# A change to a kernel

A Trainium2 kernel in raw Bass. Each change is traced through the code before it is run; then its result is given, and at the end why.

## The inputs

From the reference program:

~~~python
kernel_name = 'mk_perceiver_d1_seqx_r8_8704a6'
~~~

The reference program's inputs, by name, type and shape:

~~~text
x: float32 [1, 64, 256]
ctx_2048: float32 [1, 6272, 256]
L0_xattn_Wq: float32 [256, 256]
L0_xattn_Wk: float32 [256, 256]
L0_xattn_Wv: float32 [256, 256]
L0_attn_wq_codes: float32 [256, 2048]
L0_attn_wq_scales: float32 [8, 2048]
L0_attn_bq: float32 [2048]
L0_attn_wk_codes: float32 [256, 2048]
L0_attn_wk_scales: float32 [8, 2048]
L0_attn_bk: float32 [2048]
L0_attn_wv_codes: float32 [256, 2048]
L0_attn_wv_scales: float32 [8, 2048]
L0_attn_bv: float32 [2048]
L0_attn_wo_codes: float32 [2048, 256]
L0_attn_wo_scales: float32 [64, 256]
L0_attn_bo: float32 [256]
L0_ffn_gate_w: float32 [8, 256]
L0_ffn_gate_bias: float32 [8]
L0_ffn_shared_gw: float32 [704, 256]
L0_ffn_shared_dw: float32 [256, 352]
L0_ffn_up_w: float32 [8, 352, 256]
L0_ffn_down_w: float32 [8, 256, 176]
~~~

## The kernel

This version passes the check below. Parts that the changes do not touch are left out, as marked.

~~~python
from contextlib import ExitStack
import concourse.bass as bass
from concourse import mybir
F32 = mybir.dt.float32
F32R = mybir.dt.float32r
F16 = mybir.dt.float16
U32 = mybir.dt.uint32
ACT = mybir.ActivationFunctionType
ALU = mybir.AluOpType
AX_X = mybir.AxisListType.X
P = 128
N = 64
D = 256
DC = D // P
M = 6272
T = M // P
XH, XD = 32, 8
PAIRS = XH // 2
TERMS = 3
ROWS = TERMS * XD
RT = P // 4
KC = XH * RT // P
RG = P // RT
VW = 2 * XD + 1
CT = 32
CG = P // CT
HALF = N * XH // 2
SH, SD = 16, 128
HJ = SH // 2
HB = HJ // 2
FEAT = SH * SD
QB = 32
WS = 1024
RING = 4
NSL = DC * FEAT // WS
NB = D // QB
NQKV = 3 * NSL
UNITS = 4 * NSL
EARLY, LATE = 3, 14
# ... lines 40 to 54 stand in the diff
    def __init__(self, i, c):
        self.i, self.c = i, c
    def ahead(self, k):
        return Tile(self.i, self.c + k)
    def exists(self):
        return self.i is not None or 0 <= self.c < T
    def slot(self, n):
        return self.c % n
    def count(self, per=1, plus=0):
        at = per * self.c + plus
# ... lines 65 to 78 stand in the diff
    for c in range(LOOP1, LAST + 1):
        body(Tile(None, c))
def wait(engine, semaphore, count):
    if count is not None:
        engine.wait_ge(semaphore, count)
def perceiver(nc, x, ctx_t, xwq, xwkv, codes, scales, wo_scales, qkv_bias, bo, gate_w, gate_bias,
              up_w, down_w, eye, expert_ids, out):
    with ExitStack() as stack:
        def sb(name, shape, dt=F32):
            return stack.enter_context(nc.sbuf_tensor(name, shape, dt))
# ... lines 89 to 91 left out
        def ready(name):
            if name not in once:
                once[name] = sem(name)
            return once[name]
# ... lines 96 to 99 left out
        eps_rms = sb("eps_rms", [P, 1])
        x_sb = sb("x_sb", [N, D])
        wq_sb = sb("wq_sb", [P, DC, D])
        wkv_f = sb("wkv_f", [P, DC, 2 * D])
        wkv_hi = sb("wkv_hi", [P, DC, 2 * D], F32R)
        wkv_lo = sb("wkv_lo", [P, DC, 2 * D], F32R)
        w_all = sb("w_all", [P, 4 * NSL, WS])
        s_ring = sb("s_ring", [P, RING, WS // DC])
        bias_t = sb("bias_t", [SD, 3, SH])
        bo_sb = sb("bo_sb", [N, D])
# ... lines 110 to 132 stand in the diff
        mv = sb("mv", [N, 2])
        rs = sb("rs", [N, 4])
        q_f = sb("q_f", [N, D])
        q_sq = sb("q_sq", [N, D])
        q_ss = sb("q_ss", [N, 3, XH])
        q_n = sb("q_n", [N, D])
        q_room = sb("q_room", [N, XH, RT], F16)
        o_sb = sb("o_sb", [P, CG * P])
        o_den = sb("o_den", [N, 2, PAIRS])
        o_cat = sb("o_cat", [N, PAIRS, 2, XD])
        x1 = sb("x1", [N, D])
        x1b, x2 = q_f, q_sq
        qk_sb = room[:, 0:FEAT].rearrange("p (w s n) -> p w s n", w=2, s=2)
        v_tok = room[:, FEAT:FEAT + 1024]
        pT = room[:, 3072:3584].rearrange("p (i m) -> p i m", m=P)
# ... lines 148 to 160 left out
        g_m1 = sb("g_m1", [P, E])
        g_m = sb("g_m", [P, E])
        g_w = sb("g_w", [P, E])
        g_sum = sb("g_sum", [P, 2])
        g_we = sb("g_we", [P, E // 2])
# ... lines 166 to 172 stand in the diff
        ps_qkT = [[ps[:, 6, :], ps[:, 0, :]], [ps[:, 7, :], ps[:, 1, :]]]
        ps_v = [ps[:, 4, :], ps[:, 5, :]]
        ps_s = [ps[:, 2 + s, 0:2 * P] for s in range(2)]
        ps_pT = [ps[:, 6 + s, 0:2 * P] for s in range(2)]
        ps_oTh = [[ps[:, 2 * s + b, 0:HB * N].rearrange("p (j n) -> p j n", n=N) for b in range(2)] for s in range(2)]
        ps_wo, ps_down = ps[:, 7, 0:D], ps[:, 6, 0:D]
        ctx_in = [sem(f"ctx_in{k}") for k in range(4)]
        ctx_hi_done, ctx_lo_done = sem("ctx_hi_done"), sem("ctx_lo_done")
        kv_mm, sq_done, ss_done = sem("kv_mm"), sem("sq_done"), sem("ss_done")
        ln_done, r_done, kn_done = sem("ln_done"), sem("r_done"), sem("kn_done")
        k1_done, k2_done, v_done = sem("k1_done"), sem("k2_done"), sem("v_done")
        keys_in = [sem(f"keys_in{k}") for k in range(4)]
        scores_mm, exp_done, pv_done = sem("scores_mm"), sem("exp_done"), sem("pv_done")
        unit_in = [sem(f"unit_in{u}") for u in range(UNITS)]
        unit_done = sem("unit_done")
        qk_mm, v_mm, q_out, k_out, v_out = sem("qk_mm"), sem("v_mm"), sem("q_out"), sem("k_out"), sem("v_out")
# ... lines 189 to 197 left out
        def key_part(tile, a):
            return key_parts(tile)[:, :, a, :]
        block = stack.enter_context(nc.Block())
        @block.sync
        def _(sp):
            sp.dma_start(x_sb[:], x).then_inc(ready("x_in"), 16)
            sp.dma_start(wkv_f[:, 1], xwkv[:, 1]).then_inc(ready("wkv_in1"), 16)
            def load(t):
                if t >= 4:
                    sp.wait_ge(ctx_hi_done, t - 3)
                    sp.wait_ge(ctx_lo_done, t - 3)
                sp.dma_start(ctx_f[:, t % 4], ctx_t[t]).then_inc(ctx_in[t % 4], 16)
            def turn(t):
                sp.wait_ge(k2_done, t + 1)
                if t >= 4:
                    sp.wait_ge(scores_mm, t - 3)
                rows = k12[:, t % 4].rearrange("p h w -> p (h w)")
                sp.dma_start_transpose(kT[:, t % 4], rows).then_inc(keys_in[t % 4], 16)
            def load_codes(u, half):
                cols = slice(half * 512, (half + 1) * 512)
                sp.dma_start(w_all[:, u, cols], codes[:, u, cols]).then_inc(unit_in[u], 16)
            def load_scales(u):
                if u < NQKV:
                    if u >= RING:
                        sp.wait_ge(unit_done, u - RING + 1)
                    sp.dma_start(s_ring[:, u % RING], scales[u].unsqueeze(0).to_broadcast(
                        [P // NB, NB, 512])).then_inc(unit_in[u], 16)
                else:
                    k = DC * (u % 2)
                    sp.wait_ge(unit_done, u - 1 if u >= LATE else NQKV - RING + k + DC)
# ... lines 228 to 241 stand in the diff
                if EARLY <= u < LATE and piece == 2:
                    load_scales(u)
# ... lines 244 to 271 stand in the diff
        @block.gpsimd
        def _(pool):
            pool.memset(zeros[:], 0.0).then_inc(ready("zeros"), 1)
            pool.memset(q_room[:, :, ROWS:RT], 0.0).then_inc(ready("pads"), 1)
            pool.memset(k12[:, :, :, ROWS:RT], 0.0).then_inc(ready("pads"), 1)
            pool.memset(v_sb[:, :, :, VW - 1], 1.0).then_inc(ready("v_ones"), 1)
            pool.wait_ge(ready("eye_in"), 16)
            nc.gpsimd.tensor_copy(ident16[:], ident[:]).then_inc(ready("ident16"), 1)
            def dequantise(u, piece):
                if piece == 0:
                    pool.wait_ge(unit_in[u], 3 * 16)
                w = w_all[:, u].rearrange("p (c n) -> p c n", c=DC)
                if u < NQKV:
                    scale = s_ring[:, u % RING].unsqueeze(1).to_broadcast([P, DC, WS // DC])
                else:
                    scale = s_ring[:, DC * (u % 2):DC * (u % 2) + DC]
                lo, hi = THIRDS[piece]
# ... lines 289 to 308 stand in the diff
            for u in range(LATE, UNITS):
                for piece in range(len(THIRDS)):
                    dequantise(u, piece)
        def layernorm_act(act, name):
            act.wait_ge(ready(name + "_stats"), 2)
            nc.scalar.activation(rs[:, 0:1], mv[:, 1:2], ACT.Ln, bias=eps_ln[0:N]).then_inc(ready(name + "_ln"), 1)
            act.wait_ge(ready(name + "_ln"), 1)
            nc.scalar.activation(rs[:, 1:2], rs[:, 0:1], ACT.Exp, scale=-0.5).then_inc(ready(name + "_r"), 1)
        @block.scalar
        def _(act):
# ... lines 319 to 321 left out
            act.dma_start(ctx_f[:, 0], ctx_t[0]).then_inc(ctx_in[0], 16)
            act.wait_ge(ready("eps_set"), 2)
            layernorm_act(act, "ln1")
            def rounded_weights(c):
                act.wait_ge(ready(f"wkv_in{c}"), 16)
                nc.scalar.activation(wkv_hi[:, c], wkv_f[:, c], ACT.Copy).then_inc(ready(f"wkv_hi{c}"), 1)
            rounded_weights(0)
            act.wait_ge(ctx_in[0], 16)
            nc.scalar.activation(ctx_hi[:, 0], ctx_f[:, 0], ACT.Copy).then_inc(ctx_hi_done, 1)
            rounded_weights(1)
            def queries_copied():
                act.wait_ge(ready("q_mm"), 1)
                nc.scalar.activation(q_f[:], ps[0:N, 0, 0:D], ACT.Copy).then_inc(ready("q_copied"), 1)
                act.wait_ge(ready("q_copied"), 1)
                nc.scalar.activation(q_sq[:], q_f[:], ACT.Square).then_inc(ready("q_sq"), 1)
            def queries_rms():
                act.wait_ge(ready("q_ss"), 1)
                nc.scalar.activation(q_ss[:, 1], q_ss[:, 0], ACT.Ln, bias=eps_rms[0:N],
# ... lines 340 to 373 stand in the diff
                nc.scalar.activation(qk_sb[:, 0, s], ps_qk[0][s], ACT.Copy).then_inc(q_out, 1)
                act.wait_ge(qk_mm, 2 * s + 2)
                nc.scalar.activation(qk_sb[:, 1, s], ps_qk[1][s], ACT.Copy).then_inc(k_out, 1)
            for s in range(2):
                pairs = slice(2 * s, 2 * s + 2)
                act.wait_ge(att_shifted, s + 1)
                nc.scalar.activation(s_p[:, pairs], s_p[:, pairs], ACT.Exp, scale=float(SD) ** -0.5).then_inc(att_exp, 1)
                act.wait_ge(v_mm, s + 1)
                nc.scalar.activation(v_tok[:, s * 512:(s + 1) * 512], ps_v[s], ACT.Copy).then_inc(v_out, 1)
                act.wait_ge(pT_mm, s + 1)
                nc.scalar.activation(pT[:, pairs], ps_pT[s].rearrange("p (i m) -> p i m", m=P),
                                     ACT.Copy).then_inc(pT_out, 1)
            layernorm_act(act, "ln3")
            act.wait_ge(ready("gate_mm"), 1)
            nc.scalar.activation(g_sc[:], ps[:, 6, 0:E], ACT.Sigmoid).then_inc(ready("gate_scores"), 1)
            def hidden_out(r):
                act.wait_ge(hT_mm, r + 1)
                nc.scalar.activation(heT[:, r], ps[0:HC, r, 0:2 * P].rearrange("p (s m) -> p s m", s=2),
                                     ACT.Copy).then_inc(hT_out, 1)
            for r in range(NR):
                act.wait_ge(up_mm, r + 1)
                nc.scalar.activation(sig[:, r], ps[:, r, 0:H], ACT.Sigmoid).then_inc(sig_done, 1)
# ... lines 396 to 399 left out
        def layernorm_dve(dve, name, src):
# ... lines 401 to 409 left out
            nc.vector.tensor_scalar(rs[:, 3:4], rs[:, 2:3], rs[:, 1:2], rs[:, 1:2], ALU.mult,
                                    ALU.mult).then_inc(newton, 1)
            dve.wait_ge(newton, 2)
            nc.vector.tensor_scalar(rs[:, 2:3], rs[:, 3:4], -0.5, 1.5, ALU.mult, ALU.add).then_inc(newton, 1)
            dve.wait_ge(newton, 3)
            nc.vector.tensor_scalar(rs[:, 3:4], rs[:, 2:3], rs[:, 1:2], None, ALU.mult).then_inc(newton, 1)
            dve.wait_ge(newton, 4)
            nc.vector.tensor_scalar(h_sb[:].rearrange("p (c r b) -> p b c r", c=DC, b=NB),
                                    src.rearrange("p (b c r) -> p b c r", b=NB, c=DC), mv[:, 0:1], rs[:, 3:4],
                                    ALU.subtract, ALU.mult).then_inc(ready(name + "_h"), 1)
        @block.vector
        def _(dve):
            nc.vector.memset(eps_ln[:], LN_EPS).then_inc(ready("eps_set"), 1)
# ... lines 423 to 435 stand in the diff
                nc.vector.tensor_reduce(q_ss[:, 0], q_sq[:].rearrange("p (h d) -> p h d", d=XD), AX_X,
                                        ALU.add).then_inc(ready("q_ss"), 1)
            def queries_split():
                dve.wait_ge(ready("q_r"), 1)
                nc.vector.scalar_tensor_tensor(
                    qn, q_f[:].rearrange("p (h d) -> p h d", d=XD), float(XD) ** -0.5,
                    q_ss[:, 2].unsqueeze(2).to_broadcast([N, XH, XD]), ALU.mult, ALU.mult).then_inc(
                    ready("q_n"), 1)
                dve.wait_ge(ready("q_n"), 1)
                for a in (0, 2):
                    nc.vector.tensor_copy(q_parts[:, :, a, :], qn).then_inc(ready("q_parts"), 1)
                dve.wait_ge(ready("q_parts"), 2)
                nc.vector.tensor_tensor(q_parts[:, :, 1, :], qn, q_parts[:, :, 0, :],
                                        ALU.subtract).then_inc(ready("q_parts"), 1)
            def queries_placed():
# ... lines 451 to 510 stand in the diff
            dve.wait_ge(ready("o_den"), 1)
            for h in range(2):
                nc.vector.tensor_tensor(
                    o_cat[:, :, h, :].rearrange("p (c f) d -> p f c d", f=2),
                    ps_oT[:, h, :, h * XD:(h + 1) * XD].rearrange("p (f c) d -> p f c d", f=2),
                    o_den[:, h].rearrange("p (f c) -> p f c", f=2).unsqueeze(3).to_broadcast([N, 2, KC, XD]),
                    ALU.mult).then_inc(ready("o_cat"), 1)
# ... lines 518 to 525 left out
            nc.vector.tensor_copy(hT[:], ps[:, 5, 0:DC * N].rearrange("p (c n) -> p c n", c=DC)).then_inc(
# ... lines 527 to 534 left out
            def shifted(s):
# ... lines 536 to 540 left out
                nc.vector.tensor_tensor(s_p[:, pairs], sc, s_max[:, pairs].unsqueeze(3).to_broadcast([P, 2, 2, N]),
                                        ALU.subtract).then_inc(att_shifted, 1)
# ... lines 543 to 614 left out
        def _(pe):
            def transpose_h(name):
                pe.wait_ge(ready(name + "_h"), 1)
                for c in range(DC):
                    last = nc.tensor.transpose(ps[:, 5, c * N:(c + 1) * N], h_sb[:, c * P:(c + 1) * P],
                                               ident[0:N, 0:N])
                last.then_inc(ready(name + "_hT_mm"), 1)
            def keep_busy(n, bank=3):
                for _ in range(n):
                    nc.tensor.matmul(ps[:, bank, :], zeros[:, 0:P], zeros[:], start=True, stop=True, skip_group_check=True)
            def contract(dst, rhs, **flags):
                for c in range(DC):
                    last = nc.tensor.matmul(dst, hT[:, c, :], rhs(c), start=(c == 0), stop=(c == DC - 1))
# ... lines 628 to 633 left out
            def queries_mm():
                pe.wait_ge(ready("wq_in"), 16)
                pe.wait_ge(ready("ln1_hT"), 1)
                contract(ps[0:N, 0, 0:D], lambda c: wq_sb[:, c, :]).then_inc(ready("q_mm"), 1)
            def queries_turned():
                pe.wait_ge(ready("q_parts"), 3)
                pe.wait_ge(ready("ident16"), 1)
                pe.wait_ge(ready("pads"), 2)
                flat = q_room[:].rearrange("p r w -> p (r w)")
                for c in range(KC):
                    last = nc.tensor.transpose(ps[:, 1, :].bitcast(F16)[:, c * N:(c + 1) * N],
                                               flat[:, c * P:(c + 1) * P], ident16[0:N, 0:N])
                last.then_inc(ready("qT_mm"), 1)
            def scores(t):
                if t.i is None and t.c == 0:
# ... lines 649 to 697 stand in the diff
                    at = g * P + h * N
                    last = nc.tensor.transpose(ps[0:N, h, g * P:(g + 1) * P], o_sb[:, at:at + N], ident[:])
            last.then_inc(ready("oT_cross"), 1)
            keep_busy(16)
# ... lines 702 to 708 stand in the diff
                                                w_all[:, 3 * (2 * b + s) + w, c * 512:(c + 1) * 512],
                                                start=(c == 0), stop=(c == DC - 1), skip_group_check=True)
                return last
            def turn_heads(w, s, copied, done):
                pe.wait_ge(copied, s + 1)
                for j in range(HB):
                    last = nc.tensor.transpose(ps_qkT[w][s][:, j * P:(j + 1) * P],
                                               qk_sb[:, w, s, j * SD:(j + 1) * SD], ident[:])
                last.then_inc(done, 1)
            def attend(s):
                pe.wait_ge(biased, 2 * s + 2)
                for j in range(s * HB, (s + 1) * HB):
                    a, i = j % 2, j // 2 % 2
                    for b in range(2):
                        at = (2 * i + b) * N
                        last = nc.tensor.matmul(ps_s[s][a * N:(a + 1) * N, at:at + N], qkT[:, 0, j, b],
                                                qkT[:, 1, j, b], start=True, stop=True, skip_group_check=True)
                last.then_inc(att_mm, 1)
            def turn_probs(s):
                pe.wait_ge(att_p, s + 1)
                for i in range(2):
                    last = nc.tensor.transpose(ps_pT[s][:, i * P:(i + 1) * P],
                                               s_p[:, 2 * s + i].rearrange("p b k -> p (b k)"), ident[:])
                last.then_inc(pT_mm, 1)
            def weigh(s):
                pe.wait_ge(v_out, s + 1)
                pe.wait_ge(pT_out, s + 1)
                for j in range(s * HB, (s + 1) * HB):
                    a, i = j % 2, j // 2
                    for b in range(2):
                        last = nc.tensor.matmul(ps_oTh[s][b][:, j % HB], v_tok[b * N:(b + 1) * N, j * SD:(j + 1) * SD],
                                                pT[b * N:(b + 1) * N, i, a * N:(a + 1) * N], start=True, stop=True,
                                                skip_group_check=True)
                last.then_inc(oT_mm, 1)
            wo = w_all[:, NQKV:].rearrange("p s (h n) -> p (s h) n", n=D)
            def join_heads(s):
                pe.wait_ge(oT_out, 2 * s + 2)
                for j in range(s * HB, (s + 1) * HB):
                    for b in range(2):
# ... lines 748 to 767 stand in the diff
            pe.wait_ge(pT_out, 2)
            pe.wait_ge(unit_done, UNITS)
            join_heads(0)
            join_heads(1).then_inc(ready("wo_mm"), 1)
            keep_busy(13)
            transpose_h("ln3")
            pe.wait_ge(ready("ln3_hT"), 1)
            for a in range(2):
                for c in range(DC):
                    last = nc.tensor.matmul(ps[a * N:(a + 1) * N, 6, 0:E], hT[:, c, :], gate_sb[:, c, :],
                                            start=(c == 0), stop=(c == DC - 1), skip_group_check=True)
            last.then_inc(ready("gate_mm"), 1)
            pe.wait_ge(ready("up_in"), NR * 16)
            def go_up(r):
                for c in range(DC):
                    for a in range(2):
                        last = nc.tensor.matmul(ps[a * N:(a + 1) * N, r, 0:2 * H], hT[:, c, :], up_sb[:, c, r, a],
                                                start=(c == 0), stop=(c == DC - 1), skip_group_check=True)
                last.then_inc(up_mm, 1)
            def turn_hidden(r):
                pe.wait_ge(hid_done, r + 1)
                for s in range(2):
                    last = nc.tensor.transpose(ps[0:HC, r, s * P:(s + 1) * P], hid[:, r, s * HC:(s + 1) * HC], ident[:])
                last.then_inc(hT_mm, 1)
            def go_down(r):
                pe.wait_ge(hT_out, r + 1)
                for s in range(2):
                    for a in range(2):
                        last = nc.tensor.matmul(ps_down[a * N:(a + 1) * N], heT[:, r, s, a * N:(a + 1) * N],
# ... lines 797 to 869 left out
~~~

## The check

Each version is built for the chip and then run in the instruction-level simulator with its race detector on. The run must end, and the outputs must be finite and agree with the reference within bounds. A version can fail by a data race, a semaphore race, a deadlock, NaN or inf, wrong values, a read of memory that it has not written, or a refusal by the build. The simulator fills memory that was never written with NaN and refuses most reads of bytes that still belong to an earlier tile. The race detector takes semaphore waits and drains, with what follows from them, as order. Queue order serves between TensorE's matmuls and transposes, except in the row-tile case below; on another engine it does not order a compute instruction's write after an earlier compute instruction's read, whatever the distance. It also counts as data races, when nothing orders them, two engines on one PSUM bank and 32-partition quadrant, reads included; two matmuls from different row tiles of one tiling mode into one bank and quadrant; and two Pool instructions in which different Q7 cores both read or both write the same 16 partitions, the cores being counted from each operand's start partition. A wait on an engine's compute instruction covers its earlier compute instructions. Most reads of SBUF or PSUM bytes last written under another tensor's name are refused, padding included.

## Change 1, to the kernel above

~~~diff
--- before.py
+++ after.py
@@ -40,15 +40,16 @@
 E, TOPK, H, HS = 8, 2, 176, 352
 HC = H // 2
 NR = E // 2 + 1
-U = 8
-PROJ, KV, TR, PV = 5, 4, 3, -1
-FIRST, LAST = -(PROJ + 1), T - PV
-HEAD = KV
-LOOP0 = 1 - PV
-ITERS = (T - PROJ - 1 - LOOP0) // U
+U = 12
+SPLIT, PROJ, KEYS = 7, 5, 4
+FIRST, LAST = -1, T
+HEAD = 4
+LOOP0 = 3
+ITERS = (T - SPLIT - LOOP0) // U
 LOOP1 = LOOP0 + ITERS * U
-LAG = 7
-DEQ_AT = [3 * u + 3 * max(0, u - NQKV + 1) for u in range(LATE)]
+BANKS, VALUES, PROBS = 3, 12, 3
+LOADED = 10
+DEQ_AT = [2 + 3 * u + (1, 2)[u - NQKV] if u >= NQKV else 2 + 3 * u for u in range(LATE)]
 THIRDS = ((0, 172), (172, 344), (344, 512))
 LN_EPS, RMS_EPS = 1e-5, 1e-6
 class Tile:
@@ -65,14 +66,21 @@
         if self.i is None:
             return at if at > 0 else None
         return self.i * (U * per) + at
+    def is_odd(self):
+        return self.c % 2 == 1
+    def batch(self, plus=0):
+        if self.i is None and self.c < 2:
+            return self.c + 1 + plus if self.c + 1 + plus > 0 else None
+        at = self.c // 2 + 2 + plus
+        if self.i is None:
+            return at if at > 0 else None
+        return self.i * (U // 2) + at
     def landed(self):
         n = (self.c // 4 + 1) * 16
         return n if self.i is None else self.i * (16 * U // 4) + n
-def steps(engine, body, after):
+def steps(engine, body):
     for c in range(FIRST, LOOP0):
         body(Tile(None, c))
-        if c in after:
-            after[c]()
     with engine.Fori(0, ITERS) as i:
         for j in range(U):
             body(Tile(i, LOOP0 + j))
@@ -110,23 +118,23 @@
         gate_sb = sb("gate_sb", [P, DC, E])
         gb_sb = sb("gb_sb", [P, E])
         up_sb = sb("up_sb", [P, DC, NR, 2, 2 * H])
-        dn_sb = sb("dn_sb", [HC, NR, 2, 2, D])
         ctx_f = sb("ctx_f", [P, 4, DC, P])
         ctx_hi = sb("ctx_hi", [P, 2, DC, P], F32R)
         ctx_lo = sb("ctx_lo", [P, 2, DC, P], F32R)
         k_sq = sb("k_sq", [P, 2, D])
-        k_ss = sb("k_ss", [P, 2, XH])
-        k_ln = sb("k_ln", [P, 2, XH])
-        k_r = sb("k_r", [P, 2, XH])
+        k_ss = sb("k_ss", [P, 2, 2, XH])
+        k_ln = sb("k_ln", [P, 2, 2, XH])
+        k_r = sb("k_r", [P, 2, 2, XH])
         k_n = sb("k_n", [P, 2, D])
         k12 = sb("k12", [P, 4, XH, RT], F16)
-        v_flat = sb("v_flat", [P, 8 * PAIRS * VW])
-        v_sb = v_flat[:].rearrange("p (s r v) -> p s r v", s=8, r=PAIRS)
+        late = sb("late", [P, NR * 4 * D])
+        dn_sb = late[0:HC, :].rearrange("p (r a s d) -> p r a s d", r=NR, a=2, s=2)
+        v_sb = late[:, 0:VALUES * PAIRS * VW].rearrange("p (s r v) -> p s r v", s=VALUES, r=PAIRS)
         kT = sb("kT", [P, 4, KC, P], F16)
         qT = sb("qT", [P, KC, N], F16)
         zeros = sb("zeros", [P, 512], F16)
-        room = sb("room", [P, 4 * HALF])
-        probs = room[:, 0:4 * HALF].rearrange("p (s g n) -> p s g n", s=2, g=RG)
+        room = sb("room", [P, PROBS * 2 * HALF])
+        probs = room[:].rearrange("p (s g n) -> p s g n", s=PROBS, g=RG)
         h_sb = sb("h_sb", [N, D])
         hT = sb("hT", [P, DC, N])
         bn = sb("bn", [N, 6])
@@ -166,7 +174,7 @@
         sig, act_g, hid = (room[:, k * NR * H:(k + 1) * NR * H].rearrange("p (r n) -> p r n", n=H) for k in range(3))
         heT = room[0:HC, 3 * NR * H:3 * NR * H + 2 * NR * P].rearrange("p (r s m) -> p r s m", r=NR, s=2)
         ps = stack.enter_context(nc.psum_tensor("ps", [P, 8, 512], F32))
-        ps_kv = [ps[:, 4, :], ps[:, 5, :]]
+        ps_kv = [ps[:, 4, :], ps[:, 5, :], ps[:, 7, :]]
         ps_o = ps[:, 6, :]
         ps_oT = ps[0:N, 0:2, :].rearrange("p s (r v) -> p s r v", v=CT)
         ps_qk = [[ps[:, 0, :], ps[:, 2, :]], [ps[:, 1, :], ps[:, 3, :]]]
@@ -228,14 +236,12 @@
                     sp.dma_start(s_ring[:, k:k + DC].rearrange("p c n -> p (c n)"),
                                  wo_scales[u - NQKV].unsqueeze(0).to_broadcast(
                                      [QB, P // QB, WS])).then_inc(unit_in[u], 16)
-            def load_early(t):
-                u = t - (LAG - EARLY)
-                if u >= 0:
-                    for half in range(2):
-                        load_codes(u, half)
-                    load_scales(u)
-            def load_piece(t):
-                u, piece = divmod(t - LAG, 4)
+            def load_unit(u):
+                for half in range(2):
+                    load_codes(u, half)
+                load_scales(u)
+            def load_piece(p):
+                u, piece = divmod(p, 4)
                 u += EARLY
                 if EARLY <= u < LATE and piece < 2:
                     load_codes(u, piece)
@@ -244,28 +250,41 @@
                 if u < EARLY + len(small) and piece == 3:
                     dst, src = small[u - EARLY]
                     sp.dma_start(dst, src).then_inc(ready("small_in"), 16)
-            def load_round(r):
+            def load_up(r):
                 sp.dma_start(up_sb[:, :, r], up_w[:, :, r]).then_inc(ready("up_in"), 16)
+            def load_down(r):
                 sp.dma_start(dn_sb[:, r], down_w[:, r]).then_inc(ready("down_in"), 16)
             small = ((bias_t[:], qkv_bias), (bo_sb[:], bo.to_broadcast([N, D])), (gate_sb[:], gate_w),
                      (gb_sb[:], gate_bias.to_broadcast([P, E])), (iota[:], expert_ids))
             sp.dma_start(wq_sb[:], xwq).then_inc(ready("wq_in"), 16)
-            load(1)
-            for t in range(2, T + LAG):
-                if t >= LAG:
-                    turn(t - LAG)
-                if t < T:
-                    load(t)
-                if t < LAG:
-                    load_early(t)
-                else:
-                    load_piece(t)
+            for t in range(1, 5):
+                load(t)
+            load_unit(0)
+            load(5)
+            load(6)
+            turn(0)
+            load_unit(1)
+            load(7)
+            load(8)
+            turn(1)
+            load_unit(2)
+            turn(2)
+            turn(3)
+            for a in range(-1, T - PROJ, 2):
+                for k in range(2):
+                    if a + LOADED + k < T:
+                        load(a + LOADED + k)
+                    load_piece(a + 1 + k)
+                for k in range(2):
+                    if a + PROJ + k < T:
+                        turn(a + PROJ + k)
             for u in range(LATE, UNITS):
-                for half in range(2):
-                    load_codes(u, half)
-                load_scales(u)
+                load_unit(u)
             for r in range(NR):
-                load_round(r)
+                load_up(r)
+            sp.wait_ge(pv_done, T)
+            for r in range(NR):
+                load_down(r)
             sp.wait_ge(ready("y"), 1)
             sp.dma_start(out, x_sb[:]).then_inc(ready("out_written"), 16)
             sp.wait_ge(ready("out_written"), 16)
@@ -289,20 +308,32 @@
                 done = nc.gpsimd.tensor_tensor(w[:, :, lo:hi], w[:, :, lo:hi], scale[:, :, lo:hi], ALU.mult)
                 if piece == len(THIRDS) - 1:
                     done.then_inc(unit_done, 1)
+            def context_low(k):
+                t = Tile(None, k)
+                pool.wait_ge(ctx_hi_done, k + 1)
+                nc.gpsimd.tensor_tensor(ctx_lo[:, t.slot(2)], ctx_f[:, t.slot(4)],
+                                        ctx_hi[:, t.slot(2)].bitcast(F32), ALU.subtract).then_inc(ctx_lo_done, 1)
+            def keys_low(k):
+                t = Tile(None, k)
+                pool.wait_ge(k1_done, k + 1)
+                nc.gpsimd.tensor_tensor(key_part(t, 2), k_n[:, t.slot(2)].rearrange("p (h d) -> p h d", d=XD),
+                                        key_part(t, 0), ALU.subtract).then_inc(k2_done, 1)
+            context_low(0)
+            context_low(1)
+            context_low(2)
+            keys_low(0)
+            context_low(3)
+            context_low(4)
+            keys_low(1)
+            context_low(5)
+            keys_low(2)
+            keys_low(3)
             for c in range(FIRST, LAST + 1):
-                t = Tile(None, c)
-                split, keys = t.ahead(PROJ + 1), t.ahead(TR)
-                if split.exists():
-                    wait(pool, ctx_hi_done, split.count(plus=1))
-                    nc.gpsimd.tensor_tensor(ctx_lo[:, split.slot(2)], ctx_f[:, split.slot(4)],
-                                            ctx_hi[:, split.slot(2)].bitcast(F32),
-                                            ALU.subtract).then_inc(ctx_lo_done, 1)
-                if keys.exists():
-                    wait(pool, k1_done, keys.count(plus=1))
-                    nc.gpsimd.tensor_tensor(
-                        key_part(keys, 2),
-                        k_n[:, keys.slot(2)].rearrange("p (h d) -> p h d", d=XD),
-                        key_part(keys, 0), ALU.subtract).then_inc(k2_done, 1)
+                for k in range(2):
+                    if c % 2 == 1 and c + SPLIT + k < T:
+                        context_low(c + SPLIT + k)
+                    if c % 2 == 0 and c + KEYS + k < T:
+                        keys_low(c + KEYS + k)
                 for u, first in enumerate(DEQ_AT):
                     if first <= c < first + len(THIRDS):
                         dequantise(u, c - first)
@@ -340,34 +371,60 @@
                                      scale=1.0 / XD).then_inc(ready("q_ln"), 1)
                 act.wait_ge(ready("q_ln"), 1)
                 nc.scalar.activation(q_ss[:, 2], q_ss[:, 1], ACT.Exp, scale=-0.5).then_inc(ready("q_r"), 1)
-            def exps(t, half):
+            def squares(r):
+                wait(act, kv_mm, r.count(plus=1))
+                wait(act, ss_done, r.count(plus=-1))
+                nc.scalar.activation(k_sq[:, r.slot(2)], ps_kv[r.slot(BANKS)][:, 0:D], ACT.Square).then_inc(sq_done, 1)
+            def values_first(r):
+                nc.scalar.activation(
+                    v_sb[:, r.slot(VALUES), :, 0:2 * XD],
+                    ps_kv[r.slot(BANKS)][:, D:2 * D].rearrange("p (r v) -> p r v", v=2 * XD),
+                    ACT.Copy).then_inc(v_done, 1)
+            def keys_rms(r, first, last):
+                a = r.slot(4) // 2
+                wait(act, ss_done, r.count(plus=1))
+                nc.scalar.activation(k_ln[:, a, first:last + 1], k_ss[:, a, first:last + 1], ACT.Ln, bias=eps_rms[:],
+                                     scale=1.0 / XD).then_inc(ln_done, 1)
+                wait(act, ln_done, r.batch())
+                wait(act, kn_done, r.count(plus=-3 - last))
+                nc.scalar.activation(k_r[:, a, first:last + 1], k_ln[:, a, first:last + 1], ACT.Exp,
+                                     scale=-0.5).then_inc(r_done, 1)
+            def exps(t):
                 wait(act, scores_mm, t.count(plus=1))
-                wait(act, pv_done, t.count(2, half - 3))
-                banks = slice(2 * half, 2 * half + 2)
-                nc.scalar.activation(probs[:, t.slot(2), banks].rearrange("p g n -> p (g n)"),
-                                     ps[:, banks, :].rearrange("p g n -> p (g n)"), ACT.Exp).then_inc(exp_done, 1)
+                wait(act, pv_done, t.count(plus=1 - PROBS))
+                nc.scalar.activation(probs[:, t.slot(PROBS)].rearrange("p g n -> p (g n)"),
+                                     ps[:, 0:RG, :].rearrange("p g n -> p (g n)"), ACT.Exp).then_inc(exp_done, 1)
+            first = [Tile(None, k) for k in range(HEAD)]
+            squares(first[0])
+            keys_rms(first[0], 0, 0)
+            queries_copied()
+            act.wait_ge(kn_done, 1)
+            values_first(first[0])
+            squares(first[1])
+            values_first(first[1])
+            queries_rms()
+            keys_rms(first[1], 1, 1)
+            squares(first[2])
+            values_first(first[2])
+            squares(first[3])
+            values_first(first[3])
+            keys_rms(first[3], 0, 1)
             def step(t):
-                if t.exists():
-                    exps(t, 0)
-                r = t.ahead(KV)
-                if r.exists():
-                    a = r.slot(2)
-                    wait(act, kv_mm, r.count(plus=1))
-                    wait(act, ss_done, r.count(plus=-1))
-                    nc.scalar.activation(k_sq[:, a], ps_kv[a][:, 0:D], ACT.Square).then_inc(sq_done, 1)
-                if r.i is None and 0 <= r.c < HEAD:
-                    nc.scalar.activation(v_sb[:, r.slot(8), :, 0:2 * XD], ps_kv[r.slot(2)][:, D:2 * D].rearrange("p (r v) -> p r v", v=2 * XD),
-                                         ACT.Copy).then_inc(v_done, 1)
-                if t.exists():
-                    exps(t, 1)
-                if r.exists():
-                    wait(act, ss_done, r.count(plus=1))
-                    nc.scalar.activation(k_ln[:, a], k_ss[:, a], ACT.Ln, bias=eps_rms[:],
-                                         scale=1.0 / XD).then_inc(ln_done, 1)
-                    wait(act, ln_done, r.count(plus=1))
-                    wait(act, kn_done, r.count(plus=-1))
-                    nc.scalar.activation(k_r[:, a], k_ln[:, a], ACT.Exp, scale=-0.5).then_inc(r_done, 1)
-            steps(act, step, {-4: queries_copied, -3: queries_rms})
+                if t.i is None and t.c == FIRST:
+                    exps(t.ahead(1))
+                elif t.exists() and not (t.i is None and t.c == 0):
+                    exps(t)
+                if t.is_odd():
+                    for r in (t.ahead(PROJ), t.ahead(PROJ + 1)):
+                        if r.exists():
+                            squares(r)
+                else:
+                    r = t.ahead(KEYS)
+                    if r.ahead(1).exists():
+                        keys_rms(r.ahead(1), 0, 1)
+                    elif r.exists():
+                        keys_rms(r, 0, 0)
+            steps(act, step)
             layernorm_act(act, "ln2")
             for s in range(2):
                 act.wait_ge(qk_mm, 2 * s + 1)
@@ -423,13 +480,15 @@
             nc.vector.memset(eps_rms[:], RMS_EPS).then_inc(ready("eps_set"), 1)
             dve.wait_ge(ready("x_in"), 16)
             layernorm_dve(dve, "ln1", x_sb[:])
-            for c in range(DC):
+            def weights_low(c):
                 dve.wait_ge(ready(f"wkv_hi{c}"), 1)
                 nc.vector.tensor_tensor(wkv_lo[:, c], wkv_f[:, c], wkv_hi[:, c].bitcast(F32), ALU.subtract).then_inc(
                     ready(f"wkv_lo{c}"), 1)
+            weights_low(0)
             dve.wait_ge(ready("ln1_hT_mm"), 1)
             nc.vector.tensor_copy(hT[:], ps[:, 5, 0:DC * N].rearrange("p (c n) -> p c n", c=DC)).then_inc(
                 ready("ln1_hT"), 1)
+            weights_low(1)
             qn = q_n[:].rearrange("p (h d) -> p h d", d=XD)
             def queries_squared():
                 dve.wait_ge(ready("q_sq"), 1)
@@ -451,60 +510,71 @@
                 dve.wait_ge(ready("qT_mm"), 1)
                 nc.vector.tensor_copy(qT[:], ps[:, 1, :].bitcast(F16)[:, 0:KC * N].rearrange(
                     "p (c n) -> p c n", c=KC)).then_inc(ready("qT"), 1)
-            def split_context(t):
-                split = t.ahead(PROJ + 1)
-                if split.i is None and split.c == 0:
-                    return
-                if split.exists():
-                    a = split.slot(4)
-                    n = (split.c // 4 + 1) * 16
-                    dve.wait_ge(ctx_in[a], n if split.i is None else split.i * (16 * U // 4) + n)
-                    if split.i is None and split.c == 1:
-                        dve.wait_ge(ctx_hi_done, 1)
-                    wait(dve, kv_mm, split.count(plus=-1))
-                    nc.vector.tensor_copy(ctx_hi[:, split.slot(2)], ctx_f[:, a]).then_inc(ctx_hi_done, 1)
+            def split_context(split):
+                a = split.slot(4)
+                dve.wait_ge(ctx_in[a], split.landed())
+                if split.i is None and split.c == 1:
+                    dve.wait_ge(ctx_hi_done, 1)
+                wait(dve, kv_mm, split.count(plus=-1))
+                nc.vector.tensor_copy(ctx_hi[:, split.slot(2)], ctx_f[:, a]).then_inc(ctx_hi_done, 1)
             def keys_summed(r):
                 wait(dve, sq_done, r.count(plus=1))
-                wait(dve, ln_done, r.count(plus=-1))
-                nc.vector.tensor_reduce(k_ss[:, r.slot(2)], k_sq[:, r.slot(2)].rearrange(
+                wait(dve, ln_done, r.batch(-2))
+                nc.vector.tensor_reduce(k_ss[:, r.slot(4) // 2, r.slot(2)], k_sq[:, r.slot(2)].rearrange(
                     "p (h d) -> p h d", d=XD), AX_X, ALU.add).then_inc(ss_done, 1)
             def values_copied(r):
                 wait(dve, kv_mm, r.count(plus=1))
-                wait(dve, pv_done, r.count(2, -10))
+                wait(dve, pv_done, r.count(plus=-SPLIT))
                 if r.i is None and r.c == HEAD:
                     dve.wait_ge(v_done, HEAD)
                 nc.vector.tensor_copy(
-                    v_sb[:, r.slot(8), :, 0:2 * XD],
-                    ps_kv[r.slot(2)][:, D:2 * D].rearrange("p (r v) -> p r v", v=2 * XD)).then_inc(v_done, 1)
+                    v_sb[:, r.slot(VALUES), :, 0:2 * XD],
+                    ps_kv[r.slot(BANKS)][:, D:2 * D].rearrange("p (r v) -> p r v", v=2 * XD)).then_inc(v_done, 1)
             def keys_scaled(r):
                 kn = k_n[:, r.slot(2)].rearrange("p (h d) -> p h d", d=XD)
-                wait(dve, r_done, r.count(plus=1))
+                wait(dve, r_done, r.batch())
                 wait(dve, k2_done, r.count(plus=-1))
                 nc.vector.tensor_tensor(
-                    kn, ps_kv[r.slot(2)][:, 0:D].rearrange("p (h d) -> p h d", d=XD),
-                    k_r[:, r.slot(2)].unsqueeze(2).to_broadcast([P, XH, XD]), ALU.mult).then_inc(kn_done, 1)
+                    kn, ps_kv[r.slot(BANKS)][:, 0:D].rearrange("p (h d) -> p h d", d=XD),
+                    k_r[:, r.slot(4) // 2, r.slot(2)].unsqueeze(2).to_broadcast([P, XH, XD]),
+                    ALU.mult).then_inc(kn_done, 1)
                 wait(dve, kn_done, r.count(plus=1))
                 back = r.ahead(-4)
                 if back.exists():
                     dve.wait_ge(keys_in[back.slot(4)], back.landed())
                 nc.vector.tensor_copy(key_parts(r)[:, :, 0:2, :], kn.unsqueeze(2).to_broadcast(
                     [P, XH, 2, XD])).then_inc(k1_done, 1)
+            first = [Tile(None, k) for k in range(HEAD + 2)]
+            split_context(first[1])
+            keys_summed(first[0])
+            split_context(first[2])
+            keys_scaled(first[0])
+            queries_squared()
+            split_context(first[3])
+            keys_summed(first[1])
+            queries_split()
+            keys_scaled(first[1])
+            split_context(first[4])
+            keys_summed(first[2])
+            queries_placed()
+            split_context(first[5])
+            keys_summed(first[3])
+            keys_scaled(first[2])
+            keys_scaled(first[3])
             def step(t):
-                r = t.ahead(KV)
-                if r.i is None and r.c < HEAD:
-                    if r.exists():
-                        keys_summed(r)
-                    split_context(t)
-                    if r.exists():
-                        keys_scaled(r)
+                if t.is_odd():
+                    for split, r in ((t.ahead(SPLIT), t.ahead(PROJ)), (t.ahead(SPLIT + 1), t.ahead(PROJ + 1))):
+                        if split.exists():
+                            split_context(split)
+                        if r.exists():
+                            keys_summed(r)
+                            values_copied(r)
                 else:
-                    split_context(t)
-                    if r.exists():
-                        keys_summed(r)
-                        values_copied(r)
-                        keys_scaled(r)
-            steps(dve, step, {-4: queries_squared, -3: queries_split, -2: queries_placed})
-            dve.wait_ge(pv_done, 2 * T)
+                    for r in (t.ahead(KEYS), t.ahead(KEYS + 1)):
+                        if r.exists():
+                            keys_scaled(r)
+            steps(dve, step)
+            dve.wait_ge(pv_done, T)
             nc.vector.tensor_copy(o_sb[:], ps_o).then_inc(ready("o_sb"), 1)
             dve.wait_ge(ready("oT_cross"), 1)
             nc.vector.reciprocal(o_den[:], ps_oT[:, :, :, VW - 1]).then_inc(ready("o_den"), 1)
@@ -649,49 +719,81 @@
                     pe.wait_ge(ready("qT"), 1)
                     pe.wait_ge(ready("v_ones"), 1)
                 pe.wait_ge(keys_in[t.slot(4)], t.landed())
-                wait(pe, exp_done, t.count(2))
+                wait(pe, exp_done, t.count())
                 for c in range(KC):
                     for g in range(RG):
                         rows = slice(g * RT, g * RT + ROWS)
                         last = nc.tensor.matmul(ps[:, g, c * N:(c + 1) * N], kT[rows, t.slot(4), c], qT[rows, c],
                                                 start=(c == 0), stop=(c == KC - 1), skip_group_check=True)
                 last.then_inc(scores_mm, 1)
-            def values(t, half):
-                wait(pe, exp_done, t.count(2, half + 1))
-                if half == 0:
-                    wait(pe, v_done, t.count(plus=1))
-                for c in range(KC):
-                    j, g = c % CG, 2 * half + c // CG
-                    last = nc.tensor.matmul(ps_o[CT * j:CT * j + VW, g * P:(g + 1) * P], v_sb[:, t.slot(8), 2 * c + half],
-                                            probs[:, t.slot(2), 2 * half:2 * half + 2, c * N:(c + 1) * N], start=False,
-                                            stop=False, skip_group_check=True)
+            def values(t):
+                wait(pe, exp_done, t.count(plus=1))
+                wait(pe, v_done, t.count(plus=1))
+                for half in range(2):
+                    for c in range(KC):
+                        j, g = c % CG, 2 * half + c // CG
+                        last = nc.tensor.matmul(ps_o[CT * j:CT * j + VW, g * P:(g + 1) * P],
+                                                v_sb[:, t.slot(VALUES), 2 * c + half],
+                                                probs[:, t.slot(PROBS), 2 * half:2 * half + 2, c * N:(c + 1) * N],
+                                                start=False, stop=False, skip_group_check=True)
                 last.then_inc(pv_done, 1)
+            def project(kv):
+                a = kv.slot(2)
+                bank = ps_kv[kv.slot(BANKS)]
+                wait(pe, v_done, kv.count(plus=1 - BANKS))
+                wait(pe, kn_done, kv.count(plus=1 - BANKS))
+                wait(pe, ctx_hi_done, kv.count(plus=1))
+                for c in range(DC):
+                    nc.tensor.matmul(bank, ctx_hi[:, a, c], wkv_hi[:, c], start=(c == 0), stop=False)
+                    nc.tensor.matmul(bank, ctx_hi[:, a, c], wkv_lo[:, c], start=False, stop=False)
+                wait(pe, ctx_lo_done, kv.count(plus=1))
+                for c in range(DC):
+                    last = nc.tensor.matmul(bank, ctx_lo[:, a, c], wkv_hi[:, c], start=False, stop=(c == DC - 1))
+                last.then_inc(kv_mm, 1)
+            def project_first():
+                pe.wait_ge(ctx_hi_done, 1)
+                for c in range(DC):
+                    pe.wait_ge(ready(f"wkv_hi{c}"), 1)
+                    nc.tensor.matmul(ps_kv[0], ctx_hi[:, 0, c], wkv_hi[:, c], start=(c == 0), stop=False)
+                pe.wait_ge(ctx_lo_done, 1)
+                for c in range(DC):
+                    nc.tensor.matmul(ps_kv[0], ctx_lo[:, 0, c], wkv_hi[:, c], start=False, stop=False)
+                for c in range(DC):
+                    pe.wait_ge(ready(f"wkv_lo{c}"), 1)
+                    last = nc.tensor.matmul(ps_kv[0], ctx_hi[:, 0, c], wkv_lo[:, c], start=False, stop=(c == DC - 1))
+                last.then_inc(kv_mm, 1)
+            project_first()
+            queries_mm()
+            project(Tile(None, 1))
+            project(Tile(None, 2))
+            queries_turned()
+            project(Tile(None, 3))
+            def drained(n):
+                pe.wait_ge(kn_done, T - 2)
+                pe.wait_ge(v_done, T - 2)
+                keep_busy(n, 5)
             def step(t):
-                pv, kv = t.ahead(PV), t.ahead(PROJ)
-                if t.exists():
+                ending = t.i is None and t.c > T - PROJ
+                if t.i is None and t.c == FIRST:
+                    scores(t.ahead(1))
+                elif t.exists() and not (t.i is None and t.c == 0):
                     scores(t)
-                for half in range(2):
-                    if pv.exists():
-                        values(pv, half)
-                if t.i is None and t.c >= T - PROJ:
-                    keep_busy(4, 7)
-                if kv.exists():
-                    wait(pe, ctx_hi_done, kv.count(plus=1))
-                    wait(pe, v_done, kv.count(plus=-1))
-                    wait(pe, kn_done, kv.count(plus=-1))
-                    a = kv.slot(2)
-                    for c in range(DC):
-                        if kv.i is None and kv.c == 0:
-                            pe.wait_ge(ready(f"wkv_hi{c}"), 1)
-                        nc.tensor.matmul(ps_kv[a], ctx_hi[:, a, c], wkv_hi[:, c], start=(c == 0), stop=False)
-                        if kv.i is None and kv.c == 0:
-                            pe.wait_ge(ready(f"wkv_lo{c}"), 1)
-                        nc.tensor.matmul(ps_kv[a], ctx_hi[:, a, c], wkv_lo[:, c], start=False, stop=False)
-                    wait(pe, ctx_lo_done, kv.count(plus=1))
-                    for c in range(DC):
-                        last = nc.tensor.matmul(ps_kv[a], ctx_lo[:, a, c], wkv_hi[:, c], start=False, stop=(c == DC - 1))
-                    last.then_inc(kv_mm, 1)
-            steps(pe, step, {-5: queries_mm, -2: queries_turned})
+                if ending:
+                    if t.c == T - PROJ + 2:
+                        values(t.ahead(-2))
+                    if t.c > T - PROJ + 1:
+                        values(t.ahead(-1))
+                    if t.c < T:
+                        drained(4)
+                elif t.is_odd():
+                    for kv in (t.ahead(PROJ), t.ahead(PROJ + 1)):
+                        if kv.exists():
+                            project(kv)
+                else:
+                    for pv in (t.ahead(-2), t.ahead(-1)):
+                        if pv.exists():
+                            values(pv)
+            steps(pe, step)
             pe.wait_ge(ready("o_sb"), 1)
             for h in range(2):
                 for g in range(CG):
@@ -702,7 +804,7 @@
             transpose_h("ln2")
             pe.wait_ge(ready("ln2_hT"), 1)
             pe.wait_ge(unit_done, NQKV)
-            def project(dst, w, s):
+            def project_heads(dst, w, s):
                 for c in range(DC):
                     for b in range(2):
                         last = nc.tensor.matmul(dst[b * N:(b + 1) * N], hT[:, c, :],
@@ -748,20 +850,20 @@
                         last = nc.tensor.matmul(ps_wo[b * N:(b + 1) * N], oT[:, b, j], wo[:, b * HJ + j],
                                                 start=(j == 0), stop=(j == HJ - 1), skip_group_check=True)
                 return last
-            project(ps_qk[0][0], 0, 0).then_inc(qk_mm, 1)
-            project(ps_qk[1][0], 1, 0).then_inc(qk_mm, 1)
+            project_heads(ps_qk[0][0], 0, 0).then_inc(qk_mm, 1)
+            project_heads(ps_qk[1][0], 1, 0).then_inc(qk_mm, 1)
             turn_heads(0, 0, q_out, att_qT)
-            project(ps_qk[0][1], 0, 1).then_inc(qk_mm, 1)
+            project_heads(ps_qk[0][1], 0, 1).then_inc(qk_mm, 1)
             turn_heads(1, 0, k_out, att_kT)
-            project(ps_qk[1][1], 1, 1).then_inc(qk_mm, 1)
+            project_heads(ps_qk[1][1], 1, 1).then_inc(qk_mm, 1)
             pe.wait_ge(q_out, 2)
             attend(0)
             turn_heads(0, 1, q_out, att_qT)
             turn_heads(1, 1, k_out, att_kT)
-            project(ps_v[0], 2, 0).then_inc(v_mm, 1)
+            project_heads(ps_v[0], 2, 0).then_inc(v_mm, 1)
             attend(1)
             turn_probs(0)
-            project(ps_v[1], 2, 1).then_inc(v_mm, 1)
+            project_heads(ps_v[1], 2, 1).then_inc(v_mm, 1)
             weigh(0)
             turn_probs(1)
             weigh(1)
~~~

### Trace

1. The hunks in order.
 - Constants: U=12, SPLIT=7, PROJ=5, KEYS=4, FIRST=-1, LAST=49, LOOP0=3, ITERS=(49-7-3)//12=3, LOOP1=39; BANKS=3, VALUES=12, PROBS=3; DEQ_AT.
 - `Tile.batch` and `is_odd`; `steps` loses `after`.
 - Buffers: `late` holds `v_sb` and `dn_sb`; `k_ss`, `k_ln`, `k_r` gain a dimension; `room` holds three probability slots; `ps_kv` gains bank 7.
 - SP: load order, `load_down` behind `pv_done`.
 - Pool: unrolled head, pairs by parity.
 - ACT: one exp per tile, batched RMS, unrolled head.
 - DVE: paired work, unrolled head.
 - PE: `project`, `project_first`, `values` with one increment, `drained`; `project_heads` is a rename.

2. Do slots and counts survive the loop? U=12 divides by 2, 3, 4 and 12, so slots repeat. `landed` adds 16*12/4=48 per trip, three loads per slot. Static steps are -1..2, loop 3..38, tail 39..49. The furthest loop access is 38+8=46, inside T=49.

3. `batch`: RMS runs for tile 0, tile 1, then (2,3), (4,5). It gives 1, 2, 3, 3, 4, 4. Tile 48 gives 24+2=26; the increments are 2+23+1=26. A loop trip adds 6 for 12 tiles. The counts agree.

4. Does `wait(act, kn_done, r.count(plus=-3 - last))` protect `k_r`? For r=5 it waits for 5-4=1, while slot 0 was read by tiles 0 and 1, which needs 2. That is short by one. The same function first waits `ss_done` >= 6, raised by `keys_summed(5)` on DVE at step -1, behind `keys_scaled(3)`. A wait covers that engine's earlier instructions, so `keys_scaled(1)` is covered. In the steady state the sums at step t follow scalings through t+4, while the old readers are t+1 and t+2. `k_ln` is covered as well, since those scalings waited `r_done`. The short count is harmless.

5. `k_ss`: `keys_summed(8)` waits `batch(-2)`=4, the Ln of (4,5), same slot. Tile 4 waits 2 and tile 6 waits 3. `k_sq`: `squares(r)` waits `ss_done` >= r-1, tile r-2. Both hold.

6. PSUM banks 4, 5, 7. `project(kv)` waits `v_done` and `kn_done` at kv-2, so tile kv-3 is read out; its square is implied by `kn_done`. Reads by two engines on one bank count too. `keys_summed(r)` waits `sq_done` before `values_copied(r)`, so ACT has left the bank. In the head, ACT waits `kn_done` 1 before `values_first(first[0])`; tile 1's copy precedes `keys_rms(first[1], 1, 1)`, whose `r_done` gates `keys_scaled(1)`; tiles 2 and 3 likewise. Bank 5 held the LN1 transpose: `queries_mm` waits `ln1_hT` before `project(1)`. All ordered.

7. Does `drained` collide in bank 5? Tiles 46, 47, 48 use banks 5, 7, 4. Waiting for 47 in `kn_done` and `v_done` covers tile 46. Those come from DVE steps 42 and 41, and PE waits first at step 45; nothing is circular.

8. Context buffers. `split_context(6)` waits `kv_mm` 5; PE had waited `ctx_lo_done` 5 for tile 4, so the Pool read of `ctx_hi` slot 0 is over. `context_low(k)` waits `ctx_hi_done` k+1, which followed `kv_mm` k-1, so `ctx_lo` is free. SP reloads `ctx_f` after both counts reach t-3.

9. Can the head hang? PE: tile 0, queries, tiles 1 and 2, `queries_turned`, tile 3. DVE: `keys_scaled(first[0])` gets `r_done` 1, then `queries_squared` needs ACT's square, which needs only `q_mm`. ACT then squares tile 1, copies, and `queries_rms` gets `q_ss`. DVE splits 3, sums 1, splits queries, scales 1, splits 4 (`kv_mm` 3), sums 2, places queries, splits 5 (`kv_mm` 4). `project(3)` needs `v_done` 1, `kn_done` 1 and `ctx_lo_done` 4; Pool reaches `context_low(3)` after `keys_low(0)`. SP's `load(8)` needs low count 5, which precedes `keys_low(1)`. Every wait is met.

10. First steps: PE at -1 does scores 0 and projects 4, 5; DVE splits 6, 7 needing `kv_mm` 5, 6. SP's `load(10)` needs tile 6 split, and turns 0..3 are already issued. SP's `turn(5)` needs `scores_mm` 2 from step 1, independent of load 11. In the middle, DVE step 7 needs load 15 from a=5, after `turn(9)`, which needs `scores(5)`. No cycle.

11. Probabilities: `exps(t)` waits `pv_done` t-2, tile t-3 in the same slot. Odd t gets it from PE step t-1, even t from step t-2. `values_copied(t+6)` waits t-1, also from step t-1. The wait is stricter than the 12-slot reuse needs. Tail: step 44 does values 42, 43; 46 does 44, 45; 47, 48, 49 do 46, 47, 48. `exps(47)` needs 45, met at step 46. The total is 49=T, as the DVE waits.

12. `v_done` has two incrementing engines. `values_copied(4)` waits `v_done` >= HEAD=4, so DVE adds only after ACT's four.

13. Dequantising: unit 4's scales at a=5 need unit 0, finished at c=4. Unit 11 is loaded at a=33 and used at c=35; unit 12 at a=37, used at 39; unit 13 at a=41, used at 43. Unit 12's scales wait for 10, done at c=31. At a=37 `load(47)` needs low tile 43 from c=35, before unit 12's use. No loop of waits.

14. `late` has 5120 words; `v_sb` needs 12*16*17=3264. `load_down` overwrites only after `pv_done` 49, after all V reads and, through them, V writes and the ones memset. `room` needs 3920 words at most in the printed views, of 6144. Space changes by -20480-8704+20480+8192+768=+256 bytes; growth is small.

15. k12 and kT: DVE waits `keys_in` of r-4 before rewriting, `turn` waits `scores_mm` t-3. `k_n` is guarded by `k2_done` r-1. The four-bank exp reads 2048 elements; the Trainium skill gives 4K as ScalarE's PSUM limit. The initialisation of bank 6 is in lines left out and untouched.

16. Weighing: no fault is met. The riskiest access is ACT's write of `k_r` with a count short by one, closed by `wait(act, ss_done, r.count(plus=1))`. Next is the reuse of V memory for the down weights, closed by `sp.wait_ge(pv_done, T)`. The forecast is a pass, with residual doubt over the unprinted lines.

Verdict before the run: it passes the check (chance of passing: 82 in 100).

### Result

The version passed the check. It also gave the right result on a Trainium2 chip.

## Why change 1 passed

A near version failed with a data race:

~~~text
PsumBankConflict: PSUM bank conflict (core 0): Activation READ(ps) and the earlier DVE READ(ps) both use PSUM bank 4, partitions 0-31, and nothing orders them: the earlier instruction is DVE instruction #16 and engine Activation is only synchronized with DVE instructions through #14.
Prior Instruction I-1071 : DVE TensorTensor wait:S[r_done]>=1 out=[dt.float32@k_n_set:[[512, 128], [1, 256]]] in=[dt.float32@ps_set+2048:[[4096, 128], [1, 256]], dt.float32@k_r_set:[[128, 128], [1, 32], [0, 8]]] op=AluOpType.mult  update:S[kn_done]++1
[cut]
~~~

From that version to this one:

~~~diff
--- before.py
+++ after.py
@@ -399,9 +399,10 @@
             keys_rms(first[0], 0, 0)
             queries_copied()
+            act.wait_ge(kn_done, 1)
             values_first(first[0])
             squares(first[1])
+            values_first(first[1])
             queries_rms()
             keys_rms(first[1], 1, 1)
-            values_first(first[1])
             squares(first[2])
             values_first(first[2])
@@ -563,11 +564,10 @@
             def step(t):
                 if t.is_odd():
-                    for r in (t.ahead(PROJ), t.ahead(PROJ + 1)):
-                        if r.exists():
-                            values_copied(r)
-                            keys_summed(r)
-                    for split in (t.ahead(SPLIT), t.ahead(SPLIT + 1)):
+                    for split, r in ((t.ahead(SPLIT), t.ahead(PROJ)), (t.ahead(SPLIT + 1), t.ahead(PROJ + 1))):
                         if split.exists():
                             split_context(split)
+                        if r.exists():
+                            keys_summed(r)
+                            values_copied(r)
                 else:
                     for r in (t.ahead(KEYS), t.ahead(KEYS + 1)):
~~~

The easiest place to break is the pair of engines reading one `ps_kv` bank. ACT reads it in `squares` and `values_first`; DVE reads it in `keys_scaled` and `values_copied`. The check counts two engines on one bank and quadrant, reads included, and the Trainium skill's PSUM page reports that ScalarE-read against VectorE-read collides on the chip.

The near version's message names DVE instruction #16, the `ALU.mult` that waits `r_done` >= 1 and reads bank 4. That is `keys_scaled(first[0])`. The ACT instruction is not named; it is likely the copy in `values_first(first[0])`. ACT knew DVE only through #14, likely `keys_summed(first[0])`, met through `ss_done`.

Here `act.wait_ge(kn_done, 1)` stands before that copy. For tile 1, `values_first(first[1])` now precedes `keys_rms(first[1], 1, 1)`, whose `r_done` gates `keys_scaled(first[1])`. Tiles 2 and 3 are copied before `keys_rms(first[3], 0, 1)`.

In the steady state `keys_summed(r)` now runs before `values_copied(r)`. Its `wait(dve, sq_done, r.count(plus=1))` puts DVE's bank read after ACT's square. The near version copied first, behind a `kv_mm` wait that says nothing of that square. No run shows this pair, since the check stopped at the head.

The trace in hindsight. Step 6 decided it: it names the `kn_done` wait, the tile 1 order and the `sq_done` wait. Step 16 ranks the `k_r` count above them as riskiest, though the near run broke on the bank reads.

Step 2, "The furthest loop access is 38+8=46", is false: step 38 is even and reaches 43, so the furthest is 37+8=45.

Step 14, "room needs 3920 words at most in the printed views", is false: `probs = room[:]` takes all 6144; 3920 is where `heT` ends.

The pass settles that the short `k_r` count is covered and the unrolled head does not hang. The bank 6 initialisation in step 15 rested on left-out lines.

To carry over. When an unrolled or reordered pipeline head lets ScalarE and VectorE both read one PSUM bank, check each pair of reads for a wait between the engines, because a wait for the matmul that filled the bank does not order the two readers.
